# A change to a kernel

A Trainium2 kernel in raw Bass. Each change is traced through the code before it is run; then its result is given, and at the end why.

## The inputs

The reference program's inputs, by name, type and shape:

~~~text
x: float32 [64, 128, 384]
adj: int32 [64, 128, 128]
L0_gnn_W1: float32 [384, 384]
L0_gnn_b1: float32 [384]
L0_gnn_W2: float32 [384, 384]
L0_gnn_b2: float32 [384]
L0_gnn_W3: float32 [384, 384]
L0_gnn_b3: float32 [384]
L0_gnn_W4: float32 [384, 384]
L0_gnn_b4: float32 [384]
L0_ffn_weight_t: int8 [384, 384]
L0_ffn_bias: float32 [384]
~~~

## The kernel

This version passes the check below. Parts that the changes do not touch are left out, as marked.

~~~python
from contextlib import ExitStack
import concourse.bass as bass
from concourse import mybir
ALU = mybir.AluOpType
ACT = mybir.ActivationFunctionType
AX = mybir.AxisListType
F32 = mybir.dt.float32
F16 = mybir.dt.float16
BF16 = mybir.dt.bfloat16
I32 = mybir.dt.int32
U32 = mybir.dt.uint32
EPS = 1e-5
SCALE = 28.0
NEG = -1e9
KEEP = 3e38
ACT_SCALE = 0.02
EFF_SCALE = ACT_SCALE * 0.01
MAGIC = 1.5 * 2.0**23
XS = 16.0
PS = 4096.0
DIA, NOSELF, PRIOR = range(3)
BY_Y, BY_A, BY_V = range(3)
TINY = 1e-20
class Step:
    def __init__(self, eng, value, peeled):
        self.value = value
        self.peeled = peeled
        self.plus = {k: max(0, value + k) if peeled else value + k for k in (-2, -1, 0, 1, 2)}
        if not peeled:
            for k in self.plus:
                eng.compute_val(self.plus[k])
    def __add__(self, k):
        return self.plus[k]
    def __sub__(self, k):
        return self.plus[-k]
def build(nc, x, adj, W1, b1, W2, b2, W3, b3, W4, b4, Wq, bias, out):
    B, P, D = x.shape
    G = 4
    NG = B // G
    C = D // P
    Y2 = D + 1
    assert P == 128 and D % P == 0 and B % (2 * G) == 0 and D < 512
    with ExitStack() as ctx:
        def sb(name, shape, dt=F32):
            return ctx.enter_context(nc.sbuf_tensor(name, shape, dt))
        def sem(name):
            return ctx.enter_context(nc.semaphore(name))
        def sems(name, n):
            return [sem(f"{name}{i}") for i in range(n)]
        ps = ctx.enter_context(nc.psum_tensor("ps", [P, 8, 512], F32))
        ring_w = [ps[:, 4 + i, :] for i in range(4)]
        u_bank = [ps[:, i, :].bitcast(BF16) for i in (0, 1)]
        q_bank = [ps[:, i, :] for i in (2, 1, 3)]
        pt_bank = [ps[:, i, :] for i in (3, 0)]
        ft_bank = [ps[:, i, :].bitcast(F16) for i in (0, 2)]
        gt_bank = [ps[:, i, :] for i in (2, 1)]
        xt_bank = [ps[:, i, :] for i in (0, 1, 2)]
        s_bank = ps[:, 3, :]
        w_in = sb("w_in", [P, 4, C, D + 1])
        wq_in = sb("wq_in", [P, C, D // 4], I32)
        wq = sb("wq", [P, C, D], BF16)
        b9 = sb("b9", [3 * C, P])
        bcol = sb("bcol", [P, 3, C])
        brow = sb("brow", [P, 3, D])
        bwide = sb("bwide", [P, 2, C, P])
        w4t = sb("w4t", [P, C, D])
        a32 = sb("a32", [P, C, D + 1])
        c32 = sb("c32", [P, D + 1])
        c_col = sb("c_col", [P, C])
        c_diag = sb("c_diag", [P, C, P])
        b3w4 = sb("b3w4", [P, D])
        y32 = sb("y32", [P, C, 2 * D])
        a_hi = sb("a_hi", [P, C, D], F16)
        a_lo = sb("a_lo", [P, C, D], F16)
        yw_hi = sb("yw_hi", [P, C, 2 * D + 2], F16)
        yw_lo = sb("yw_lo", [P, C, 2 * D + 2], F16)
        ident = sb("ident", [P, P])
        ident16 = sb("ident16", [P, P], F16)
        identb = sb("identb", [P, P], BF16)
        wmax = sb("wmax", [P, 3 * C + 2])
        wmax_all = sb("wmax_all", [P, 3 * C + 2])
        top = sb("top", [P, 3])
        pow2 = sb("pow2", [P, 3])
# ... lines 84 to 87 left out
        c_s = sb("c_s", [P, C])
        k_att = sb("k_att", [P, 1])
        k_neg = sb("k_neg", [P, 1])
        neg_s = sb("neg_s", [P, 1])
        six_s = sb("six_s", [P, 1])
        k_out = sb("k_out", [P, 1])
        b34 = sb("b34", [P, D])
        mhalf = sb("mhalf", [P, G])
        x_t = sb("x_t", [P, 2, G, D])
        adj_t = sb("adj_t", [P, 2, G, P], I32)
        st1 = sb("st1", [P, G, 6])
        mv1 = sb("mv1", [P, G, 2])
        ve1 = sb("ve1", [P, G])
        rs1 = sb("rs1", [P, G])
        mr1 = sb("mr1", [P, G])
        nm1 = sb("nm1", [P, G])
        xn = sb("xn", [P, G, D])
        xb = sb("xb", [P, 2, G, D])
        xt_hi = sb("xt_hi", [P, 2, C, G * P], F16)
        xt_lo = sb("xt_lo", [P, 2, C, G * P], F16)
        q_hi = sb("q_hi", [P, C, G * P], F16)
        q_lo = sb("q_lo", [P, C, G * P], F16)
        y_hi = sb("y_hi", [P, 2, G, 2 * D + 2], F16)
        y_lo = sb("y_lo", [P, 2, G, 2 * D + 2], F16)
        keep0 = sb("keep0", [P, 2, G, P])
        keep1 = sb("keep1", [P, G, P])
        bound = sb("bound", [P, 2, G, P])
        masked = sb("masked", [P, 3, G, P])
        mx = sb("mx", [P, 2, G])
        mx_prior = sb("mx_prior", [P, G])
        rsum_hl = sb("rsum_hl", [P, G])
        r2 = sb("r2", [P, G])
        attmax = sb("attmax", [P, 2, G])
        ebias = sb("ebias", [P, 3, G])
        allm = sb("allm", [P, G])
        ex = sb("ex", [P, 3, G, P])
        esum = sb("esum", [P, 3, G])
        rsum = sb("rsum", [P, 3, G])
        rr = sb("rr", [P, G])
        u = sb("u", [P, G, P])
        fexp = sb("fexp", [P, G, P])
        f2 = sb("f2", [P, G, P])
        fsum = sb("fsum", [P, G])
        rf = sb("rf", [P, G])
        fn = sb("fn", [P, G, P])
        pn = sb("pn", [P, G, P])
        f_hl = sb("f_hl", [P, 2, G, P], F16)
        ft_hl = sb("ft_hl", [P, 2, G, P], F16)
        pt_hi = sb("pt_hi", [P, G * P], F16)
        pt_lo = sb("pt_lo", [P, G * P], F16)
        gt_hi = sb("gt_hi", [P, G * P], F16)
        gt_lo = sb("gt_lo", [P, G * P], F16)
        x1 = sb("x1", [P, 2, G, D])
        st2 = sb("st2", [P, G, 6])
        mv2 = sb("mv2", [P, G, 2])
        ve2 = sb("ve2", [P, G])
        rs2 = sb("rs2", [P, G])
# ... lines 145 to 148 left out
        flat_w = w_in[:].rearrange("p n c d -> p (n c d)")
        o_t = flat_w[:, 0:2 * G * D].rearrange("p (s g d) -> p s g d", s=2, g=G)
        v2 = flat_w[:, 2 * G * D:3 * G * D].rearrange("p (g d) -> p g d", g=G)
        w_loaded = sems("w_loaded", 2)
# ... lines 153 to 172 left out
        v_ready = sem("v_ready")
        scales_ready = sem("scales_ready")
        a_hi_ready = sem("a_hi_ready")
        a_ready = sem("a_ready")
        b34_ready = sem("b34_ready")
        x_loaded = sems("x_loaded", 2)
        adj_loaded = sems("adj_loaded", 2)
        stored = sems("stored", 2)
        st1_done, mv1_done, ve1_done, rs1_done, mr1_done, nm1_done = (
            sem(n) for n in ("st1_done", "mv1_done", "ve1_done", "rs1_done", "mr1_done", "nm1_done"))
        xn_done = sem("xn_done")
        xb_done = sem("xb_done")
        xt_ps = sems("xt_ps", C)
        xt_hi_done = sems("xt_hi_done", C)
        xt_lo_done = sems("xt_lo_done", C)
        y_ps = sems("y_ps", 2 * G)
        y_hi_done = sems("y_hi_done", 2 * G)
        y_lo_done = sems("y_lo_done", 2 * G)
        q_ps = sems("q_ps", C)
        q_hi_done = sems("q_hi_done", C)
        q_lo_done = sems("q_lo_done", C)
        s_ps = sem("s_ps")
        keep_done = sem("keep_done")
        bound_done = sem("bound_done")
        masked_done, mx_done, rhl_done, r2_done, attmax_done, ebias_done = (
            sem(n) for n in ("masked_done", "mx_done", "rhl_done", "r2_done", "attmax_done", "ebias_done"))
        scores_read = sem("scores_read")
        mx_prior_done = sem("mx_prior_done")
        pbias_done = sem("pbias_done")
        ex_done = sems("ex_done", 3)
        rsum_done = sem("rsum_done")
        rsum2_done = sem("rsum2_done")
        rr_done = sem("rr_done")
        u_done = sem("u_done")
        fexp_done = sem("fexp_done")
        f2_done = sem("f2_done")
        rf_done = sem("rf_done")
        fn_done = sem("fn_done")
        pn_done = sem("pn_done")
        f_hi_done = sem("f_hi_done")
        f_lo_done = sem("f_lo_done")
        pt_ps = sem("pt_ps")
        ft_ps = sem("ft_ps")
        pt_hi_done = sem("pt_hi_done")
        pt_lo_done = sem("pt_lo_done")
        ft_done = sem("ft_done")
        gt_ps = sem("gt_ps")
        gt_hi_done = sem("gt_hi_done")
        gt_lo_done = sem("gt_lo_done")
        o_ps = sems("o_ps", G)
# ... lines 223 to 232 left out
        z_ps = sems("z_ps", G)
        x1b_done = sem("x1b_done")
        out_done = sems("out_done", G)
        x_dram = x.rearrange("(k g) n d -> k n g d", g=G)
        adj_dram = adj.rearrange("(k g) n m -> k n g m", g=G)
        out_dram = out.rearrange("(k g) n d -> k n g d", g=G)
        def steps(eng, step):
            for t in range(4):
                step(Step(eng, t, True), t % 2, t >= 1, t >= 2)
            with eng.Fori(0, (NG - 6) // 2) as i:
                for half in (0, 1):
                    step(Step(eng, 2 * i + (4 + half), False), half, True, True)
            step(Step(eng, NG - 2, True), NG % 2, True, True)
        def last(eng):
            return [Step(eng, NG + k, True) for k in (-1, 0, 1)]
        def slot_count(t, half, ahead):
            odd = (half + ahead) % 2
            if t.peeled:
                return 16 * ((t.value + ahead - odd) // 2 + 1)
            return (t.value + (ahead - odd + 2)) * 8
        block = ctx.enter_context(nc.Block())
        @block.sync
        def _(sp):
            def load_x(t, half, ahead):
                g, slot = t.value + ahead, (half + ahead) % 2
                sp.dma_start(x_t[:, slot], x_dram[g] if isinstance(g, int) else
                             x_dram[bass.ds(g, 1)].rearrange("k n g d -> (k n) g d")
                             ).then_inc(x_loaded[slot], 16)
            def load_adj(t, half, ahead):
                g, slot = t.value + ahead, (half + ahead) % 2
                sp.dma_start(adj_t[:, slot], adj_dram[g] if isinstance(g, int) else
                             adj_dram[bass.ds(g, 1)].rearrange("k n g m -> (k n) g m")
                             ).then_inc(adj_loaded[slot], 16)
            def load(t, half, ahead):
                load_x(t, half, ahead)
                load_adj(t, half, ahead)
            def load_w(n, w):
                sp.dma_start(w_in[:, n, :, 0:D], w.rearrange("(c p) d -> p c d", p=P)
                             ).then_inc(w_loaded[n], 16)
# ... lines 272 to 279 left out
            for n, row in enumerate((b3, b4, bias)):
                sp.dma_start(brow[:, n, :], row.rearrange("(a d) -> a d", a=1).to_broadcast([P, D])
                             ).then_inc(b_loaded, 16)
            load(first, 0, 1)
            sp.dma_start(wq_in[:], Wq.rearrange("(c p) m -> p c m", p=P)).then_inc(wq_loaded, 16)
            def step(t, half, b, c):
                if not (t.peeled and t.value + 2 >= NG):
                    sp.wait_ge(xb_done, t + 1)
                    sp.wait_ge(keep_done, t + 1)
                    sp.wait_ge(masked_done, t + 1)
                    load(t, half, 2)
                if c:
# ... lines 292 to 294 left out
                    dst = out_dram[g] if isinstance(g, int) else \
                        out_dram[bass.ds(g, 1)].rearrange("k n g d -> (k n) g d")
                    sp.dma_start(dst, o_t[:, half]).then_inc(stored[half], 16)
            def finish():
                for g in (NG - 3, NG - 2):
                    for i in range(G):
                        sp.wait_ge(out_done[i], g + 1)
                    sp.dma_start(out_dram[g], o_t[:, g % 2]).then_inc(stored[g % 2], 16)
                for i in range(G):
                    sp.wait_ge(out_done[i], NG)
                    sp.dma_start(out_dram[NG - 1, :, i], o_t[:, 1, i]).then_inc(stored[1], 16)
                sp.wait_ge(stored[0], 16 * (NG // 2))
                sp.wait_ge(stored[1], 16 * (NG // 2 + G - 1))
# ... lines 308 to 310 left out
        def _(pe):
            def prep():
                bank = [0]
                def take():
                    i = bank[0]
                    if i >= 8:
                        pe.wait_ge(prep_sb, i - 7)
                    bank[0] += 1
                    return ps[:, i % 8, :]
                def summed(acc, width, stationary, moving):
                    for k in range(C):
                        mm = pe.matmul(acc[:, 0:width], stationary(k), moving(k),
                                       start=(k == 0), stop=(k == C - 1))
                    mm.then_inc(prep_pe, 1)
# ... lines 325 to 353 left out
            def product(acc, pairs, opens=True, closes=True):
                for n, (st, mv) in enumerate(pairs):
                    mm = pe.matmul(acc, st, mv, start=(opens and n == 0), stop=(closes and n == len(pairs) - 1))
                return mm
            def transpose_x(chunk):
                for i in range(G):
                    mm = pe.transpose(xt_bank[chunk][:, P * i:P * (i + 1)],
                                      xn[:, i, P * chunk:P * (chunk + 1)], ident[:])
                mm.then_inc(xt_ps[chunk], 1)
            def y_unit(half, n):
                i, second = divmod(n, 2)
                lo, hi = (D, D + Y2) if second else (0, D)
                cols, rows = slice(lo, hi), slice(P * i, P * (i + 1))
                pairs = []
                for k in range(C):
                    pairs += [(xt_hi[:, half, k, rows], yw_hi[:, k, cols]),
                              (xt_hi[:, half, k, rows], yw_lo[:, k, cols]),
                              (xt_lo[:, half, k, rows], yw_hi[:, k, cols])]
                product(ring_w[n % 4][:, 0:hi - lo], pairs).then_inc(y_ps[n], 1)
            def q_unit(half, j):
                cols = slice(P * j, P * (j + 1))
                pairs = []
                for k in range(C):
                    pairs += [(a_hi[:, k, cols], xt_hi[:, half, k, :]), (a_hi[:, k, cols], xt_lo[:, half, k, :]),
                              (a_lo[:, k, cols], xt_hi[:, half, k, :])]
                product(q_bank[j], pairs).then_inc(q_ps[j], 1)
            def z_unit(i):
                product(ring_w[i][:, 0:D], [(xqt[:, i, k, :], wq[:, k, :]) for k in range(C)]
                        ).then_inc(z_ps[i], 1)
            def o_pairs(half, i):
                rows = slice(P * i, P * (i + 1))
                ys = 1 - half
                one, two = slice(0, D), slice(D, 2 * D)
                return ([(ft_hl[:, 0, i, :], y_hi[:, ys, i, one]), (ft_hl[:, 0, i, :], y_lo[:, ys, i, one]),
                         (ft_hl[:, 1, i, :], y_hi[:, ys, i, one])],
                        [(gt_hi[:, rows], y_hi[:, ys, i, two]), (gt_hi[:, rows], y_lo[:, ys, i, two]),
                         (gt_lo[:, rows], y_hi[:, ys, i, two])])
            def o_unit(half, i):
                f_pairs, pf_pairs = o_pairs(half, i)
                product(ring_w[i][:, 0:D], f_pairs + pf_pairs).then_inc(o_ps[i], 1)
            def transposes_x(t, b):
                pe.wait_ge(xn_done, t + 2)
                pe.wait_ge(ft_done, t + 0)
                transpose_x(0)
                pe.wait_ge(q_lo_done[1], t + 1)
                transpose_x(1)
                if b:
                    pe.wait_ge(gt_lo_done, t + 0)
                else:
                    pe.wait_ge(q_lo_done[0], t + 1)
                transpose_x(2)
            def quantised_t(h):
                for i in range(2):
                    for k in range(C):
                        mm = pe.transpose(u_bank[h][:, P * (C * i + k):P * (C * i + k + 1)],
                                          xq[:, 2 * h + i, P * k:P * (k + 1)], identb[:])
                mm.then_inc(xqt_ps[h], 1)
            def p_t(t, late=0):
                pe.wait_ge(pn_done, t + 0)
                for i in range(G):
                    mm = pe.transpose(pt_bank[late][:, P * i:P * (i + 1)], pn[:, i, :], ident[:])
                mm.then_inc(pt_ps, 1)
            def f_t(t, late=0):
                pe.wait_ge(f_lo_done, t + 0)
                for h in range(2):
                    for i in range(G):
                        mm = pe.transpose(ft_bank[late][:, P * (G * h + i):P * (G * h + i + 1)],
                                          f_hl[:, h, i, :], ident16[:])
                mm.then_inc(ft_ps, 1)
            def pf_t(t, late=0):
                pe.wait_ge(pt_lo_done, t + 0)
                for i in range(G):
                    rows = slice(P * i, P * (i + 1))
                    mm = product(gt_bank[late][:, rows], [
                        (f_hl[:, 0, i, :], pt_hi[:, rows]), (f_hl[:, 0, i, :], pt_lo[:, rows]),
                        (f_hl[:, 1, i, :], pt_hi[:, rows])])
                mm.then_inc(gt_ps, 1)
            def scores(t, half):
                pe.wait_ge(q_lo_done[2], t + 1)
                for i in range(G):
                    rows = slice(P * i, P * (i + 1))
                    pairs = []
                    for k in range(C):
                        pairs += [(q_hi[:, k, rows], xt_hi[:, half, k, rows]),
                                  (q_hi[:, k, rows], xt_lo[:, half, k, rows]),
                                  (q_lo[:, k, rows], xt_hi[:, half, k, rows])]
                    mm = product(s_bank[:, rows], pairs)
                mm.then_inc(s_ps, 1)
# ... lines 442 to 468 left out
            def z_units(t, units):
                for n in units:
                    pe.wait_ge(xqt_done[n // 2], t - 1)
                    pe.wait_ge(y_lo_done[4 + n], t + 1)
                    z_unit(n)
            def o_units(t, half, c):
                pe.wait_ge(ft_done, t + 0)
                pe.wait_ge(gt_lo_done, t + 0)
                pe.wait_ge(y_lo_done[2 * G - 1], t + 0)
                for n in range(G):
                    if c:
                        pe.wait_ge(out_done[n], t - 1)
                    else:
                        pe.wait_ge(y_lo_done[4 + n], t + 1)
                    o_unit(half, n)
            def step(t, half, b, c):
# ... lines 485 to 489 left out
                if b:
                    pe.wait_ge(scores_read, t + 0)
                    p_t(t)
                    if c:
# ... lines 494 to 506 left out
            def finish():
# ... lines 508 to 510 left out
                q_unit(1, 1)
                pe.wait_ge(scores_read, t + 0)
                q_unit(1, 2)
                pe.wait_ge(xqt_done[0], t - 1)
# ... lines 515 to 557 left out
        def _(act):
# ... lines 559 to 561 left out
            def prep():
                n = [0]
                def copy(dst):
                    acc = ps[:, n[0] % 8, 0:dst.shape[-1]]
                    act.wait_ge(prep_pe, n[0] + 1)
                    n[0] += 1
                    nc.scalar.activation(dst, acc, ACT.Copy).then_inc(prep_sb, 1)
# ... lines 569 to 575 left out
                act.wait_ge(prep_pe, 2 * C + 1)
                nc.scalar.activation(w_in[:, 1, :, D], ps[:, 2 * C, C:2 * C], ACT.Copy)
                copy(bcol[:].rearrange("p n c -> p (n c)"))
                for i in range(C):
# ... lines 580 to 593 left out
                    wq_in[:].rearrange("p c d -> p (c d)").bitcast(mybir.dt.int8), ACT.Copy
                    ).then_inc(wq_ready, 1)
                act.wait_ge(scales_ready, 1)
                nc.scalar.activation(a_hi[:], a32[:, :, 0:D], ACT.Copy,
                                     scale=w_scale[:, BY_A:BY_A + 1]).then_inc(a_hi_ready, 1)
            def bounds(t, half):
                act.wait_ge(keep_done, t + 1)
                act.wait_ge(scores_read, t + 0)
                nc.scalar.activation(bound[:, 0], keep0[:, half], ACT.Identity, bias=neg_s[:], scale=KEEP)
                nc.scalar.activation(bound[:, 1], keep1[:], ACT.Identity, bias=neg_s[:],
                                     scale=KEEP).then_inc(bound_done, 1)
            def y_high(t, half, n):
                i, second = divmod(n, 2)
                lo, hi = (D, D + Y2) if second else (0, D)
                act.wait_ge(y_ps[n], t + 1)
                nc.scalar.activation(y_hi[:, half, i, lo:hi], ring_w[n % 4][:, 0:hi - lo],
                                     ACT.Copy).then_inc(y_hi_done[n], 1)
            def exps(t, kind):
                for i in range(G):
                    ins = nc.scalar.activation(ex[:, kind, i], masked[:, kind, i], ACT.Exp,
                                               bias=ebias[:, kind, i:i + 1], scale=k_att[:],
                                               accum_out=esum[:, kind, i:i + 1])
                ins.then_inc(ex_done[kind], 1)
            def exps_att(t, kind):
                act.wait_ge(ebias_done, t + 0)
                ex_used, esum_used = {DIA: (u_done, rsum2_done), NOSELF: (pn_done, rsum_done)}[kind]
                act.wait_ge(ex_used, t - 1)
                act.wait_ge(esum_used, t - 1)
                exps(t, kind)
            def xt_high(t, half):
                act.wait_ge(s_ps, t + 0)
                for k in range(C):
                    act.wait_ge(xt_ps[k], t + 2)
                    nc.scalar.activation(xt_hi[:, 1 - half, k, :], xt_bank[k], ACT.Copy
                                         ).then_inc(xt_hi_done[k], 1)
            def q_high(t, j):
                act.wait_ge(q_ps[j], t + 1)
                if j == 0:
                    act.wait_ge(s_ps, t + 0)
                nc.scalar.activation(q_hi[:, j, :], q_bank[j], ACT.Identity,
                                     bias=c_s[:, j:j + 1]).then_inc(q_hi_done[j], 1)
            def exp_fused(t):
                act.wait_ge(u_done, t + 0)
                act.wait_ge(rr_done, t + 0)
                act.wait_ge(f2_done, t - 1)
                for i in range(G):
                    ins = nc.scalar.activation(fexp[:, i], u[:, i], ACT.Exp, scale=rr[:, i:i + 1])
                ins.then_inc(fexp_done, 1)
            def exp_prior(t):
                act.wait_ge(pbias_done, t + 1)
                act.wait_ge(u_done, t + 0)
                act.wait_ge(rsum2_done, t + 0)
                exps(t, PRIOR)
            def norm50(half, graphs, closes=True):
                for i in graphs:
                    ins = nc.scalar.activation(v2[:, i], x1[:, half, i], ACT.Identity,
                                               bias=nm2[:, i:i + 1], scale=rs2[:, i:i + 1])
                if closes:
                    ins.then_inc(v2_done, 1)
            def quantised_sb(t):
                act.wait_ge(z_ps[G - 1], t - 2)
                for h in range(2):
                    act.wait_ge(xqt_ps[h], t - 1)
                    nc.scalar.activation(
                        xqt[:, 2 * h:2 * h + 2].rearrange("p g c m -> p (g c m)"),
                        u_bank[h][:, 0:2 * D], ACT.Copy).then_inc(xqt_done[h], 1)
            def f_high(t):
                act.wait_ge(fn_done, t + 0)
                act.wait_ge(gt_ps, t - 1)
                act.wait_ge(ft_ps, t - 1)
                nc.scalar.activation(f_hl[:, 0], fn[:], ACT.Copy, scale=PS).then_inc(f_hi_done, 1)
            def p_t_high(t, late=0):
                act.wait_ge(pt_ps, t + 0)
                nc.scalar.activation(pt_hi[:], pt_bank[late], ACT.Copy, scale=PS).then_inc(pt_hi_done, 1)
            def f_t_sb(t, late=0):
                act.wait_ge(ft_ps, t + 0)
                act.wait_ge(o_ps[G - 1], t - 1)
                nc.scalar.activation(ft_hl[:].rearrange("p h g m -> p (h g m)"),
                                     ft_bank[late], ACT.Copy).then_inc(ft_done, 1)
            def pf_t_high(t, late=0):
                act.wait_ge(gt_ps, t + 0)
                nc.scalar.activation(gt_hi[:], gt_bank[late], ACT.Copy, scale=1.0 / PS
                                     ).then_inc(gt_hi_done, 1)
            def to_q0(t, half, b, c):
# ... lines 678 to 685 left out
                if b:
                    exps_att(t, DIA)
                y_high(t, half, 3)
                y_high(t, half, 4)
                if b:
                    exps_att(t, NOSELF)
                y_high(t, half, 5)
                if b:
# ... lines 694 to 702 left out
            def step(t, half, b, c):
                to_q0(t, half, b, c)
                if b:
                    p_t_high(t)
                    f_t_sb(t)
                q_high(t, 1)
                if b:
                    pf_t_high(t)
                q_high(t, 2)
                xt_high(t, half)
                exp_prior(t)
# ... lines 714 to 743 left out
        def _(dve):
            chained = [0]
            def chain(ins):
                chained[0] += 1
                ins.then_inc(prep_chain, 1)
                dve.wait_ge(prep_chain, chained[0])
            def stats1(t, half, ahead, i):
                if i == 0:
                    dve.wait_ge(nm1_done, t + ahead)
                    dve.wait_ge(x_loaded[(half + ahead) % 2], slot_count(t, half, ahead))
                ins = nc.vector.bn_stats(st1[:, i], x_t[:, (half + ahead) % 2, i])
                if i == G - 1:
                    ins.then_inc(st1_done, 1)
            def means1(t, ahead):
                dve.wait_ge(ident_ready, 1)
                dve.wait_ge(st1_done, t + (ahead + 1))
                for i in range(G):
                    ins = nc.vector.bn_aggr(mv1[:, i], st1[:, i])
                ins.then_inc(mv1_done, 1)
            def keeps(t, half):
                dve.wait_ge(adj_loaded[half], slot_count(t, half, 0))
                dve.wait_ge(bound_done, t + 0)
                nc.vector.tensor_scalar(keep0[:, half], adj_t[:, half], 0.0, None, ALU.not_equal)
                nc.vector.tensor_scalar(keep1[:], adj_t[:, half], 1.0, None, ALU.not_equal
                                        ).then_inc(keep_done, 1)
            def prep():
                chain(nc.vector.memset(mhalf[:], -0.5))
                def greatest(n, src):
                    return nc.vector.tensor_reduce(wmax[:, n:n + 1], src, AX.X, ALU.max,
                                                   apply_absolute_value=True)
# ... lines 774 to 777 left out
                for n, src in enumerate((0, 2)):
                    nc.vector.tensor_copy(bwide[:, n], bcol[:, src].rearrange("p (c o) -> p c o", o=1)
                                          .to_broadcast([P, C, P])).then_inc(bwide_ready, 1)
                first = Step(dve, 0, True)
                for i in range(G):
                    stats1(first, 0, 0, i)
                means1(first, 0)
                for i in range(C):
                    dve.wait_ge(prep_sb, 2 + 2 * C + i)
                    ins = greatest(C + i, y32[:, i, D:2 * D])
                ins.then_inc(y_max_ready, 1)
                def scales(lo, hi):
                    chain(nc.vector.tensor_scalar(top[:, lo:hi], top[:, lo:hi], TINY, None, ALU.max))
                    chain(nc.vector.tensor_scalar(pow2[:, lo:hi].bitcast(U32), top[:, lo:hi].bitcast(U32),
                                                  0x7F800000, None, ALU.bitwise_and))
                    chain(nc.vector.reciprocal(rpow2[:, lo:hi], pow2[:, lo:hi]))
                    return nc.vector.tensor_scalar(w_scale[:, lo:hi], rpow2[:, lo:hi], 4.0, None, ALU.mult)
                dve.wait_ge(y_max_shared, 1)
                chain(nc.vector.tensor_reduce(top[:, BY_Y:BY_Y + 1], wmax_all[:, 0:2 * C], AX.X, ALU.max))
                scales(BY_Y, BY_Y + 1).then_inc(y_scale_ready, 1)
                for i in range(C):
                    dve.wait_ge(yw_hi_ready, i + 1)
                    ins = nc.vector.scalar_tensor_tensor(
                        yw_lo[:, i, 0:2 * D], y32[:, i], w_scale[:, BY_Y:BY_Y + 1], yw_hi[:, i, 0:2 * D],
                        ALU.mult, ALU.subtract)
                ins.then_inc(yw_ready, 1)
                for i in range(C):
                    dve.wait_ge(prep_sb, 2 + 3 * C + i)
# ... lines 806 to 811 left out
                nc.vector.tensor_copy(top[:, BY_V:BY_V + 1], wmax_all[:, 3 * C + 1:3 * C + 2])
                chain(nc.vector.tensor_reduce(top[:, BY_A:BY_A + 1], wmax_all[:, 2 * C:3 * C + 1], AX.X,
                                              ALU.max))
                chain(scales(BY_A, BY_V + 1))
                pow_a, rpow_a = pow2[:, BY_A:BY_A + 1], rpow2[:, BY_A:BY_A + 1]
                scale_a, scale_v = w_scale[:, BY_A:BY_A + 1], w_scale[:, BY_V:BY_V + 1]
                chain(nc.vector.tensor_scalar(yw_hi[:, :, 2 * D], a32[:, :, D], scale_v, None, ALU.mult))
                nc.vector.scalar_tensor_tensor(yw_lo[:, :, 2 * D], a32[:, :, D], scale_v,
                                               yw_hi[:, :, 2 * D], ALU.mult, ALU.subtract
                                               ).then_inc(v_ready, 1)
                chain(nc.vector.tensor_tensor(c_diag[:], c32[:, 0:D].rearrange("p (c m) -> p c m", c=C),
                                              ident[:].rearrange("p (o m) -> p o m", o=1)
                                              .to_broadcast([P, C, P]), ALU.mult))
                chain(nc.vector.tensor_reduce(c_col[:], c_diag[:], AX.X, ALU.add))
                units = SCALE * XS * XS * 4.0
                nc.vector.tensor_scalar(r_k[:], pow2[:, BY_V:BY_V + 1], XS / units, None, ALU.mult)
                nc.vector.tensor_scalar(k_att[:], pow_a, 1.0 / units, None, ALU.mult)
                nc.vector.tensor_scalar(k_neg[:], pow_a, -1.0 / units, None, ALU.mult)
                nc.vector.tensor_scalar(neg_s[:], rpow_a, NEG * units, None, ALU.mult)
                nc.vector.tensor_scalar(six_s[:], rpow_a, 6.0 * units, None, ALU.mult)
                nc.vector.tensor_scalar(k_out[:], pow2[:, BY_Y:BY_Y + 1], 1.0 / (4.0 * XS * PS), None, ALU.mult)
# ... lines 833 to 836 left out
                dve.wait_ge(b_loaded, 16 * 3)
                chain(nc.vector.tensor_tensor(b34[:], b3w4[:], brow[:, 0, :], ALU.add))
                nc.vector.tensor_tensor(b34[:], b34[:], brow[:, 1, :], ALU.add).then_inc(b34_ready, 1)
                dve.wait_ge(scales_ready, 1)
            def a_low():
                dve.wait_ge(a_hi_ready, 1)
                nc.vector.scalar_tensor_tensor(a_lo[:], a32[:, :, 0:D], w_scale[:, BY_A:BY_A + 1], a_hi[:],
                                               ALU.mult, ALU.subtract).then_inc(a_ready, 1)
            def y_low(t, half, n):
                i, second = divmod(n, 2)
                lo, hi = (D, D + Y2) if second else (0, D)
                dve.wait_ge(y_hi_done[n], t + 1)
                nc.vector.tensor_tensor(y_lo[:, half, i, lo:hi], ring_w[n % 4][:, 0:hi - lo],
                                        y_hi[:, half, i, lo:hi], ALU.subtract).then_inc(y_lo_done[n], 1)
            def final(t, half, n):
                dve.wait_ge(z_ps[n], t - 1)
                nc.vector.scalar_tensor_tensor(o_t[:, half, n], ring_w[n][:, 0:D], EFF_SCALE,
                                               o_t[:, half, n], ALU.mult, ALU.add).then_inc(out_done[n], 1)
            def x1_rows(t, half, n):
                dve.wait_ge(o_ps[n], t + 0)
                nc.vector.scalar_tensor_tensor(x1[:, 1 - half, n], ring_w[n][:, 0:D], k_out[:],
                                               xb[:, 1 - half, n], ALU.mult, ALU.add).then_inc(x1_done[n], 1)
            def row_stats(t, prev, n, closes=False):
                dve.wait_ge(x1_done[n], t + 0)
                ins = nc.vector.bn_stats(st2[:, n], x1[:, prev, n])
                if closes:
                    ins.then_inc(st2_done, 1)
            def q_low(t, j):
                dve.wait_ge(q_hi_done[j], t + 1)
                nc.vector.scalar_tensor_tensor(q_lo[:, j, :], q_bank[j], c_s[:, j:j + 1],
                                               q_hi[:, j, :], ALU.add, ALU.subtract).then_inc(q_lo_done[j], 1)
            def xt_low(t, half):
                for k in range(C):
                    dve.wait_ge(xt_hi_done[k], t + 2)
                    nc.vector.tensor_tensor(xt_lo[:, 1 - half, k, :], xt_bank[k],
                                            xt_hi[:, 1 - half, k, :], ALU.subtract
                                            ).then_inc(xt_lo_done[k], 1)
            def row_terms(t, prev):
                dve.wait_ge(ebias_done, t - 1)
                nc.vector.tensor_tensor(rsum_hl[:], y_hi[:, prev, :, 2 * D], y_lo[:, prev, :, 2 * D],
                                        ALU.add).then_inc(rhl_done, 1)
                dve.wait_ge(rhl_done, t + 0)
                nc.vector.scalar_tensor_tensor(r2[:], rsum_hl[:], r_k[:], beta_s[:].to_broadcast([P, G]),
                                               ALU.mult, ALU.add).then_inc(r2_done, 1)
            def masked_scores(t, prev, between=None):
                row_terms(t, prev)
                dve.wait_ge(s_ps, t + 0)
                dve.wait_ge(ex_done[DIA], t - 1)
                dve.wait_ge(ex_done[NOSELF], t - 1)
                sc = s_bank.rearrange("p (g m) -> p g m", g=G)
                nc.vector.tensor_tensor(masked[:, DIA], sc, bound[:, 0], ALU.min)
                nc.vector.tensor_tensor(masked[:, NOSELF], sc, bound[:, 1], ALU.min
                                        ).then_inc(scores_read, 1)
                if between:
                    between()
                dve.wait_ge(scores_read, t + 0)
                nc.vector.tensor_reduce(mx[:], masked[:, DIA:NOSELF + 1], AX.X, ALU.max).then_inc(mx_done, 1)
                dve.wait_ge(r2_done, t + 0)
                dve.wait_ge(mx_done, t + 0)
                r2_twice = r2[:].rearrange("p (o g) -> p o g", o=1).to_broadcast([P, 2, G])
                nc.vector.scalar_tensor_tensor(attmax[:], mx[:], k_att[:], r2_twice, ALU.mult, ALU.add
                                               ).then_inc(attmax_done, 1)
                dve.wait_ge(attmax_done, t + 0)
                nc.vector.tensor_tensor(ebias[:, DIA:NOSELF + 1], r2_twice, attmax[:], ALU.subtract
                                        ).then_inc(ebias_done, 1)
            def prior(t, half):
                dve.wait_ge(bound_done, t + 1)
                dve.wait_ge(ex_done[PRIOR], t + 0)
                nc.vector.scalar_tensor_tensor(masked[:, PRIOR], adj_t[:, half], six_s[:], bound[:, 0],
                                               ALU.mult, ALU.min).then_inc(masked_done, 1)
                dve.wait_ge(masked_done, t + 1)
                nc.vector.tensor_reduce(mx_prior[:], masked[:, PRIOR], AX.X, ALU.max
                                        ).then_inc(mx_prior_done, 1)
                dve.wait_ge(mx_prior_done, t + 1)
                nc.vector.tensor_tensor(allm[:], mx_prior[:], neg_s[:].to_broadcast([P, G]), ALU.is_le)
                nc.vector.tensor_tensor(ebias[:, PRIOR], mx_prior[:], k_neg[:].to_broadcast([P, G]), ALU.mult
                                        ).then_inc(pbias_done, 1)
            def clip(graphs):
                lo, hi = graphs
                nc.vector.tensor_scalar(v2[:, lo:hi], v2[:, lo:hi], 127.0, -128.0, ALU.min, ALU.max
                                        ).then_inc(vc_done, 1)
            def quantise(graphs):
                lo, hi = graphs
                nc.vector.tensor_scalar(xq[:, lo:hi], v2[:, lo:hi], MAGIC, -MAGIC, ALU.add, ALU.add
                                        ).then_inc(xq_done, 1)
            def sums_dia_prior(t):
                dve.wait_ge(ex_done[DIA], t + 0)
                dve.wait_ge(ex_done[PRIOR], t + 0)
                dve.wait_ge(fexp_done, t - 1)
                nc.vector.reciprocal(rsum[:, DIA], esum[:, DIA])
                nc.vector.reciprocal(rsum[:, PRIOR], esum[:, PRIOR]).then_inc(rsum2_done, 1)
            def sums_product(t):
                dve.wait_ge(rsum2_done, t + 0)
                nc.vector.tensor_tensor(rr[:], rsum[:, DIA], rsum[:, PRIOR], ALU.mult).then_inc(rr_done, 1)
            def sums_noself(t):
                dve.wait_ge(ex_done[NOSELF], t + 0)
                dve.wait_ge(pn_done, t - 1)
                nc.vector.reciprocal(rsum[:, NOSELF], esum[:, NOSELF]).then_inc(rsum_done, 1)
            def fusion(t, prev):
                dve.wait_ge(fexp_done, t + 0)
                dve.wait_ge(fn_done, t - 1)
                for i in range(G):
                    ins = nc.vector.scalar_tensor_tensor(f2[:, i], keep0[:, prev, i], allm[:, i:i + 1],
                                                         fexp[:, i], ALU.max, ALU.mult,
                                                         accum_out=fsum[:, i:i + 1])
                ins.then_inc(f2_done, 1)
                dve.wait_ge(f2_done, t + 0)
                nc.vector.reciprocal(rf[:], fsum[:]).then_inc(rf_done, 1)
            def f_low(t):
                dve.wait_ge(f_hi_done, t + 0)
                nc.vector.scalar_tensor_tensor(f_hl[:, 1], fn[:], PS, f_hl[:, 0], ALU.mult,
                                               ALU.subtract).then_inc(f_lo_done, 1)
            def p_t_low(t, late=0):
                dve.wait_ge(pt_hi_done, t + 0)
                nc.vector.scalar_tensor_tensor(pt_lo[:], pt_bank[late], PS, pt_hi[:], ALU.mult,
                                               ALU.subtract).then_inc(pt_lo_done, 1)
            def pf_t_low(t, late=0):
                dve.wait_ge(gt_hi_done, t + 0)
                nc.vector.scalar_tensor_tensor(gt_lo[:], gt_bank[late], 1.0 / PS, gt_hi[:], ALU.mult,
                                               ALU.subtract).then_inc(gt_lo_done, 1)
            def means2(count, graphs):
                dve.wait_ge(ident_ready, 1)
                dve.wait_ge(st2_done, count)
                for i in graphs:
                    ins = nc.vector.bn_aggr(mv2[:, i], st2[:, i])
                ins.then_inc(mv2_done, 1)
            def to_q0(t, half, b, c, ahead):
                prev = 1 - half
# ... lines 965 to 1005 left out
            def step(t, half, b, c):
                prev = 1 - half
                to_q0(t, half, b, c, True)
                if c:
                    dve.wait_ge(x1b_done, t - 1)
                    final(t, half, 0)
                    final(t, half, 1)
# ... lines 1013 to 1023 left out
                if b:
                    dve.wait_ge(xb_done, t + 0)
                    dve.wait_ge(ve2_done, t - 1)
                    dve.wait_ge(mr2_done, t - 1)
# ... lines 1028 to 1036 left out
            def finish():
# ... lines 1038 to 1042 left out
                p_t_low(t, 1)
                dve.wait_ge(x1b_done, t - 1)
                masked_scores(t1, 1, lambda: pf_t_low(t, 1))
                dve.wait_ge(xb_done, t + 0)
                dve.wait_ge(ve2_done, t - 1)
                dve.wait_ge(mr2_done, t - 1)
# ... lines 1049 to 1067 left out
                pf_t_low(t1, 1)
                dve.wait_ge(xb_done, t1 + 0)
                dve.wait_ge(ve2_done, t1 - 1)
                dve.wait_ge(mr2_done, t1 - 1)
# ... lines 1072 to 1086 left out
                for h in range(2):
# ... lines 1088 to 1091 left out
                    quantise((2 * h, 2 * h + 2))
                    dve.wait_ge(x1b_done, t1 - 1)
                    final(t1, 0, 2 * h)
                    final(t1, 0, 2 * h + 1)
                for n in range(G):
                    dve.wait_ge(x1b_done, t2 - 1 + n // 2)
                    final(t2, 1, n)
            prep()
            steps(dve, step)
            finish()
        @block.gpsimd
        def _(pool):
            nc.gpsimd.memset(ident[:], 0.0).then_inc(ident_zero, 1)
            pool.wait_ge(ident_zero, 1)
            nc.gpsimd.affine_select(out=ident[:], in_=ident[:], compare_op=ALU.not_equal, fill=1.0, base=0,
                                    pattern=[[-1, P]], channel_multiplier=1).then_inc(ident_ready, 1)
            def norm_coefficients(mv, ve, rs, mr, nm, mv_done, ve_done, rs_done, mr_done, nm_done, scale,
                                  count, graphs=(0, G)):
                cols = slice(*graphs)
                pool.wait_ge(ident_ready, 1)
                pool.wait_ge(mv_done, count)
                nc.gpsimd.tensor_scalar(ve[:, cols], mv[:, cols, 1], scale**-2, EPS * scale**-2, ALU.mult, ALU.add
                                        ).then_inc(ve_done, 1)
                pool.wait_ge(ve_done, count)
                nc.gpsimd.tensor_tensor(rs[:, cols], ve[:, cols], mhalf[:, cols], ALU.pow).then_inc(rs_done, 1)
                pool.wait_ge(rs_done, count)
                nc.gpsimd.tensor_tensor(mr[:, cols], mv[:, cols, 0], rs[:, cols], ALU.mult).then_inc(mr_done, 1)
                pool.wait_ge(ident_ready, 1)
                pool.wait_ge(mr_done, count)
                nc.gpsimd.tensor_scalar(nm[:, cols], mr[:, cols], -1.0, 0.0, ALU.mult, ALU.add).then_inc(nm_done, 1)
            def coefficients1(t, ahead):
                norm_coefficients(mv1, ve1, rs1, mr1, nm1, mv1_done, ve1_done, rs1_done, mr1_done, nm1_done, XS,
                                  t + (ahead + 1))
            def normalise(t, half, ahead):
                pool.wait_ge(ident_ready, 1)
                pool.wait_ge(nm1_done, t + (ahead + 1))
                for k in range(C):
                    pool.wait_ge(xt_ps[k], t + ahead)
                for i in range(G):
                    ins = nc.gpsimd.tensor_scalar(xn[:, i], x_t[:, (half + ahead) % 2, i], rs1[:, i:i + 1],
                                                  nm1[:, i:i + 1], ALU.mult, ALU.add)
                ins.then_inc(xn_done, 1)
            def coefficients2(t, count, graphs):
                pool.wait_ge(ident_ready, 1)
                pool.wait_ge(v2_done, t - 2)
                norm_coefficients(mv2, ve2, rs2, mr2, nm2, mv2_done, ve2_done, rs2_done, mr2_done, nm2_done,
                                  1.0 / ACT_SCALE, count, graphs)
            def x1_bias(half, graphs):
                lo, hi = graphs
                nc.gpsimd.tensor_tensor(
                    o_t[:, half, lo:hi], x1[:, half, lo:hi], brow[:, 2, :].rearrange("p (o d) -> p o d", o=1)
                    .to_broadcast([P, hi - lo, D]), ALU.add).then_inc(x1b_done, 1)
            def exps_product(t):
                pool.wait_ge(ex_done[DIA], t + 0)
                pool.wait_ge(ex_done[PRIOR], t + 0)
                pool.wait_ge(fexp_done, t - 1)
                nc.gpsimd.tensor_tensor(u[:], ex[:, DIA], ex[:, PRIOR], ALU.mult).then_inc(u_done, 1)
            def p_norm(t):
                pool.wait_ge(rsum_done, t + 0)
                pool.wait_ge(pt_ps, t - 1)
                nc.gpsimd.tensor_tensor(pn[:], ex[:, NOSELF], rsum[:, NOSELF].rearrange("p (g o) -> p g o", o=1)
                                        .to_broadcast([P, G, P]), ALU.mult).then_inc(pn_done, 1)
            def f_norm(t):
                pool.wait_ge(rf_done, t + 0)
                pool.wait_ge(f_lo_done, t - 1)
                nc.gpsimd.tensor_tensor(fn[:], f2[:], rf[:].rearrange("p (g o) -> p g o", o=1)
                                        .to_broadcast([P, G, P]), ALU.mult).then_inc(fn_done, 1)
            def x_bias(t, half):
                for n in range(G):
                    pool.wait_ge(x1_done[n], t - 1)
                nc.gpsimd.tensor_tensor(
                    xb[:, half], x_t[:, half], b34[:].rearrange("p (o d) -> p o d", o=1)
                    .to_broadcast([P, G, D]), ALU.add).then_inc(xb_done, 1)
            def to_f(t, half, b, c):
                if c:
                    coefficients2(t, t - 1, (0, G))
                    if not (t.peeled and t.value < 4):
                        pool.wait_ge(stored[half], slot_count(t, half, -4))
                    x1_bias(half, (0, G))
                if b:
                    exps_product(t)
                    p_norm(t)
                    f_norm(t)
            def step(t, half, b, c):
                to_f(t, half, b, c)
                coefficients1(t, 1)
                normalise(t, half, 1)
                x_bias(t, half)
            def finish():
                t, t1, t2 = last(pool)
                to_f(t, 1, True, True)
                x_bias(t, 1)
                exps_product(t1)
                p_norm(t1)
                coefficients2(t1, t1 - 1, (0, G))
                f_norm(t1)
                pool.wait_ge(stored[0], slot_count(t1, 0, -4))
# ... lines 1189 to 1196 left out
            pool.wait_ge(y_max_ready, 1)
            nc.gpsimd.partition_all_reduce(wmax_all[:, 0:2 * C], wmax[:, 0:2 * C], P,
                                           bass.bass_isa.ReduceOp.max).then_inc(y_max_shared, 1)
            normalise(Step(pool, 0, True), 0, 0)
            pool.wait_ge(a_max_ready, 1)
            nc.gpsimd.partition_all_reduce(wmax_all[:, 2 * C:], wmax[:, 2 * C:], P,
                                           bass.bass_isa.ReduceOp.max).then_inc(a_max_shared, 1)
            pool.wait_ge(b34_ready, 1)
            steps(pool, step)
            finish()
_INS = ['x', 'adj', 'L0_gnn_W1', 'L0_gnn_b1', 'L0_gnn_W2', 'L0_gnn_b2', 'L0_gnn_W3', 'L0_gnn_b3',
        'L0_gnn_W4', 'L0_gnn_b4', 'L0_ffn_weight_t', 'L0_ffn_bias']
def kernel(**inputs):
# ... lines 1210 to 1214 left out
    for name in _INS:
# ... lines 1216 to 1219 left out
        args.append(nc.dram_tensor(name, a.shape, mybir.dt.from_np(a.dtype), kind="ExternalInput").ap())
    args.append(nc.dram_tensor("out", arrays["x"].shape, F32, kind="ExternalOutput").ap())
# ... lines 1222 to 1225 left out
~~~

## The check

Each version is built for the chip and then run in the instruction-level simulator with its race detector on. The run must end, and the outputs must be finite and agree with the reference within bounds. A version can fail by a data race, a semaphore race, a deadlock, NaN or inf, wrong values, a read of memory that it has not written, or a refusal by the build. The simulator fills memory that was never written with NaN and refuses most reads of bytes that still belong to an earlier tile.

## Change 1, to the kernel above

~~~diff
--- before.py
+++ after.py
@@ -56,6 +56,10 @@
         gt_bank = [ps[:, i, :] for i in (2, 1)]
         xt_bank = [ps[:, i, :] for i in (0, 1, 2)]
         s_bank = ps[:, 3, :]
+        spare = ps[:, 4, 400:512]
+        mx = spare[:, 0:2 * G].rearrange("p (k g) -> p k g", k=2)
+        attmax = spare[:, 2 * G:4 * G].rearrange("p (k g) -> p k g", k=2)
+        mx_prior = spare[:, 4 * G:5 * G]
         w_in = sb("w_in", [P, 4, C, D + 1])
         wq_in = sb("wq_in", [P, C, D // 4], I32)
         wq = sb("wq", [P, C, D], BF16)
@@ -113,11 +117,8 @@
         keep1 = sb("keep1", [P, G, P])
         bound = sb("bound", [P, 2, G, P])
         masked = sb("masked", [P, 3, G, P])
-        mx = sb("mx", [P, 2, G])
-        mx_prior = sb("mx_prior", [P, G])
         rsum_hl = sb("rsum_hl", [P, G])
         r2 = sb("r2", [P, G])
-        attmax = sb("attmax", [P, 2, G])
         ebias = sb("ebias", [P, 3, G])
         allm = sb("allm", [P, G])
         ex = sb("ex", [P, 3, G, P])
@@ -890,14 +891,14 @@
                 if between:
                     between()
                 dve.wait_ge(scores_read, t + 0)
-                nc.vector.tensor_reduce(mx[:], masked[:, DIA:NOSELF + 1], AX.X, ALU.max).then_inc(mx_done, 1)
+                nc.vector.tensor_reduce(mx, masked[:, DIA:NOSELF + 1], AX.X, ALU.max).then_inc(mx_done, 1)
                 dve.wait_ge(r2_done, t + 0)
                 dve.wait_ge(mx_done, t + 0)
                 r2_twice = r2[:].rearrange("p (o g) -> p o g", o=1).to_broadcast([P, 2, G])
-                nc.vector.scalar_tensor_tensor(attmax[:], mx[:], k_att[:], r2_twice, ALU.mult, ALU.add
+                nc.vector.scalar_tensor_tensor(attmax, mx, k_att[:], r2_twice, ALU.mult, ALU.add
                                                ).then_inc(attmax_done, 1)
                 dve.wait_ge(attmax_done, t + 0)
-                nc.vector.tensor_tensor(ebias[:, DIA:NOSELF + 1], r2_twice, attmax[:], ALU.subtract
+                nc.vector.tensor_tensor(ebias[:, DIA:NOSELF + 1], r2_twice, attmax, ALU.subtract
                                         ).then_inc(ebias_done, 1)
             def prior(t, half):
                 dve.wait_ge(bound_done, t + 1)
@@ -905,11 +906,11 @@
                 nc.vector.scalar_tensor_tensor(masked[:, PRIOR], adj_t[:, half], six_s[:], bound[:, 0],
                                                ALU.mult, ALU.min).then_inc(masked_done, 1)
                 dve.wait_ge(masked_done, t + 1)
-                nc.vector.tensor_reduce(mx_prior[:], masked[:, PRIOR], AX.X, ALU.max
+                nc.vector.tensor_reduce(mx_prior, masked[:, PRIOR], AX.X, ALU.max
                                         ).then_inc(mx_prior_done, 1)
                 dve.wait_ge(mx_prior_done, t + 1)
-                nc.vector.tensor_tensor(allm[:], mx_prior[:], neg_s[:].to_broadcast([P, G]), ALU.is_le)
-                nc.vector.tensor_tensor(ebias[:, PRIOR], mx_prior[:], k_neg[:].to_broadcast([P, G]), ALU.mult
+                nc.vector.tensor_tensor(allm[:], mx_prior, neg_s[:].to_broadcast([P, G]), ALU.is_le)
+                nc.vector.tensor_tensor(ebias[:, PRIOR], mx_prior, k_neg[:].to_broadcast([P, G]), ALU.mult
                                         ).then_inc(pbias_done, 1)
             def clip(graphs):
                 lo, hi = graphs
@@ -1137,15 +1138,16 @@
                 norm_coefficients(mv2, ve2, rs2, mr2, nm2, mv2_done, ve2_done, rs2_done, mr2_done, nm2_done,
                                   1.0 / ACT_SCALE, count, graphs)
             def x1_bias(half, graphs):
-                lo, hi = graphs
-                nc.gpsimd.tensor_tensor(
-                    o_t[:, half, lo:hi], x1[:, half, lo:hi], brow[:, 2, :].rearrange("p (o d) -> p o d", o=1)
-                    .to_broadcast([P, hi - lo, D]), ALU.add).then_inc(x1b_done, 1)
+                for i in range(*graphs):
+                    ins = nc.gpsimd.tensor_tensor(o_t[:, half, i], x1[:, half, i], brow[:, 2, :], ALU.add)
+                ins.then_inc(x1b_done, 1)
             def exps_product(t):
                 pool.wait_ge(ex_done[DIA], t + 0)
                 pool.wait_ge(ex_done[PRIOR], t + 0)
                 pool.wait_ge(fexp_done, t - 1)
-                nc.gpsimd.tensor_tensor(u[:], ex[:, DIA], ex[:, PRIOR], ALU.mult).then_inc(u_done, 1)
+                for i in range(G):
+                    ins = nc.gpsimd.tensor_tensor(u[:, i], ex[:, DIA, i], ex[:, PRIOR, i], ALU.mult)
+                ins.then_inc(u_done, 1)
             def p_norm(t):
                 pool.wait_ge(rsum_done, t + 0)
                 pool.wait_ge(pt_ps, t - 1)
@@ -1159,9 +1161,9 @@
             def x_bias(t, half):
                 for n in range(G):
                     pool.wait_ge(x1_done[n], t - 1)
-                nc.gpsimd.tensor_tensor(
-                    xb[:, half], x_t[:, half], b34[:].rearrange("p (o d) -> p o d", o=1)
-                    .to_broadcast([P, G, D]), ALU.add).then_inc(xb_done, 1)
+                for i in range(G):
+                    ins = nc.gpsimd.tensor_tensor(xb[:, half, i], x_t[:, half, i], b34[:], ALU.add)
+                ins.then_inc(xb_done, 1)
             def to_f(t, half, b, c):
                 if c:
                     coefficients2(t, t - 1, (0, G))
~~~

### Trace

1. Hunks in order.
   - Setup: adds `spare = ps[:, 4, 400:512]` with `mx` at columns 400 to 407, `attmax` at 408 to 415 and `mx_prior` at 416 to 419, all fp32 in PSUM bank 4.
   - Buffers: removes the three SBUF tensors of those names.
   - `masked_scores`: the reduction writes PSUM `mx`. The next instruction reads `mx` and writes `attmax`. The subtraction into `ebias` reads `attmax`.
   - `prior`: the reduction writes `mx_prior`. `allm` and `ebias[:, PRIOR]` read it.
   - `x1_bias`: one Pool instruction becomes one per graph, into `o_t`. `x1b_done` stays on the last.
   - `exps_product`: four instructions into `u`, with `u_done` on the last.
   - `x_bias`: four instructions into `xb`, with `xb_done` on the last.

2. Do the new columns overlap matmul data? The assertion requires `D < 512` and D a multiple of 128. The widest ring use is `D + Y2 - D = D + 1` columns. The half-bank test `u_bank[h][:, 0:2 * D]` with C transposes of 128 columns for each of 2 graphs gives 2*C*128 = 2D. `c_diag` and the stacked banks `q_bank = (2, 1, 3)` and `xt_bank = (0, 1, 2)` have three entries indexed by C chunks, so C = 3 and D = 384. The ring then uses columns 0 to 384 of bank 4. The spare columns begin at 400. Bytes do not overlap in the steady loop. The eight-bank preparation ring comes before the first uses by its consumers, and its widths are partly left out.

3. Are the operands legal? Vector may read PSUM and may write 4-byte data there; these are fp32. `scalar_tensor_tensor(attmax, mx, k_att[:], r2_twice, ...)` has one PSUM tensor input, and `r2_twice` is SBUF. The subtraction has `r2_twice` in SBUF and `attmax` in PSUM. In `prior`, `neg_s` and `k_neg` are SBUF. No instruction has two PSUM tensor inputs. Pool does not name any of the moved tensors on a printed line. Shapes stay `[P, 2, G]` and `[P, G]`. These accesses are legal as operands.

4. Is each value written before it is read? `mx` is written by the reduction that increments `mx_done`, and `dve.wait_ge(mx_done, t + 0)` precedes its reader. `attmax_done` and `mx_prior_done` do the same for the others. A matmul with its start flag clears bits over the bank but leaves unaddressed data alone, so the numbers in columns 400 and up survive if accesses do not coincide.

5. Who else uses bank 4? `ring_w[0]` is `ps[:, 4, :]`. TensorE writes it in `y_unit` for n = 0 and n = 4, in `z_unit(0)` and in `o_unit(half, 0)`. ScalarE reads it in `y_high` for n = 0 and 4. Vector reads it in `y_low`, `final` and `x1_rows` for row 0. Every one covers all four quadrants. The Trainium skill's PSUM page states that accesses by two engines to the same bank and quadrant at the same time collide even at disjoint columns. So the separation found in step 2 does not settle the matter; every bank 4 access by another engine must be ordered with the `mx`, `attmax` and `mx_prior` accesses.

6. Is the `mx` write ordered with `o_unit(half, 0)`? The printed part of the Vector `finish` issues `masked_scores(t1, 1, lambda: pf_t_low(t, 1))`, with `t` = NG - 1 and `t1` = NG. Inside it, `between()` runs `pf_t_low`, whose instruction raises `gt_lo_done` to NG - 1. Then follows `dve.wait_ge(scores_read, t + 0)` and the reduction into `mx` in bank 4, then the `attmax` write and its read. On TensorE, `o_units(t, half, c)` waits for `ft_done`, `gt_lo_done` at t, `y_lo_done[2 * G - 1]` at t and then, if `c`, for `out_done[0]` at t - 1, otherwise for `y_lo_done[4]` at t + 1. For t = NG - 1 the `gt_lo_done` wait is met by the increment just before the `mx` reduction. None of these waits names `mx_done`, `attmax_done` or `ebias_done`. The exact place of the call in TensorE's `finish` is left out, but the waits the helper carries leave `o_unit` for row 0 free to write bank 4 while Vector writes `mx`.

7. Could `out_done[0]` order it? `final(t, half, 0)` is the producer. Where `c` is true, the value wanted is t - 1 = NG - 2, a count for an earlier group; in the loop step `final(t, half, 0)` is issued right after `to_q0`. It guards the ring row's old contents and says nothing about a reduction issued after `pf_t_low`. The question stays open in the kernel's disfavour.

8. Is a middle trip better? Take t = 4. `exps_att(4)` waits `ebias_done` at 4 and sits between `y_high(t, half, n)` calls, so the attention maxima of count 4 are made while the y units of the same step are in progress. TensorE's y units for n = 0 and 4 write bank 4, and ScalarE's `y_high` waits only `y_ps[n]` at t + 1 before reading it. `y_high(t, half, 4)` stands between `exps_att(t, DIA)` and `exps_att(t, NOSELF)`. No printed wait in `y_high` names `mx_done` or `attmax_done`. The Vector order inside `to_q0` is left out, so only this much is claimed: `ebias_done` orders ScalarE after the `attmax` read of this trip, but nothing printed ties y unit 0 or its read to the reduction.

9. And `prior`? Its three accesses to bank 4 wait on `bound_done`, `ex_done[PRIOR]`, `masked_done` and `mx_prior_done`. None names `ring_w[0]`; where ScalarE calls `bounds`, which raises `bound_done`, is left out. In the reverse direction, `z_units` waits `xqt_done` and `y_lo_done[4 + n]`, neither produced after `mx_prior` is read. Its call position is left out; it is a second possible conflict.

10. Do the Pool loops break an order? `x1_bias` writes four disjoint rows, each reading `x1` and `brow`, and each core handles its own 16 partitions in order. Core k reaches the last instruction only after its share of the first three, so completion of the last on all eight cores covers them. `exps_product` and `x_bias` follow the same count: one increment per group, as before. The waits before each are untouched: `ex_done`, `fexp_done`, and `x1_done` for each n. The step count of `xb_done`, `u_done` and `x1b_done` therefore agrees with their waiters. Operands are SBUF only. These close.

11. Weighing. No new wait exists, so deadlock has no source. Values, shapes and operand rules hold. The moved statistics share bank 4 with ring row 0, and the `mx` reduction after `pf_t_low` has no order against `o_unit` for row 0, whose last condition is that very `pf_t_low`. The forecast is an unordered PSUM bank conflict between Vector and TensorE, reported as a data race.

Verdict before the run: it fails with a data race (chance of passing: 8 in 100).

### Result

The version failed with a data race.

~~~text
PsumBankConflict: PSUM bank conflict (core 0): DVE WRITE(ps) and the earlier PE WRITE(ps) both use PSUM bank 4, partitions 0-31, and nothing orders them: the earlier instruction is PE instruction #211 and engine DVE is only synchronized with PE instructions through #202.
Prior Instruction I-449 :  PE Matmult out=[dt.float32@ps_set+2048:[[4096, 128], [1, 384]]] in=[dt.float16@yw_hi_set+1540:[[2310, 128], [1, 384]], dt.float16@xt_lo_set+2560:[[3072, 128], [1, 128]]] start_tensor_calc=False stop_tensor_calc=True tile_size=(128, 128) tile_position=(0, 0)  update:S[y_ps0]++1
Current Instruction I-3258 : DVE TensorReduce wait:S[scores_read]>=1 out=[dt.float32@ps_set+2448:[[4096, 128], [1, 8]]] in=[dt.float32@masked_set:[[1536, 128], [128, 8], [1, 128]]] op=AluOpType.max axis=AxisListType.X  update:S[mx_done]++1
~~~

## Trying a fix

Steps 5 and 8 found it: the PE matmul updating `y_ps0` is #211, DVE is synchronized through #202, and the `mx` reduction at byte 2448 lies in bank 4. Bank 3 through `scores_read` can supply order; `mx_prior` also lies in bank 4 and has no printed bank guard.

~~~diff
--- before.py
+++ after.py
@@ -57,8 +57,7 @@
         xt_bank = [ps[:, i, :] for i in (0, 1, 2)]
         s_bank = ps[:, 3, :]
-        spare = ps[:, 4, 400:512]
+        spare = s_bank[:, 0:4 * G]
         mx = spare[:, 0:2 * G].rearrange("p (k g) -> p k g", k=2)
         attmax = spare[:, 2 * G:4 * G].rearrange("p (k g) -> p k g", k=2)
-        mx_prior = spare[:, 4 * G:5 * G]
         w_in = sb("w_in", [P, 4, C, D + 1])
         wq_in = sb("wq_in", [P, C, D // 4], I32)
@@ -118,4 +117,5 @@
         bound = sb("bound", [P, 2, G, P])
         masked = sb("masked", [P, 3, G, P])
+        mx_prior = sb("mx_prior", [P, G])[:]
         rsum_hl = sb("rsum_hl", [P, G])
         r2 = sb("r2", [P, G])
@@ -199,4 +199,5 @@
             sem(n) for n in ("masked_done", "mx_done", "rhl_done", "r2_done", "attmax_done", "ebias_done"))
         scores_read = sem("scores_read")
+        capped_done = sem("capped_done")
         mx_prior_done = sem("mx_prior_done")
         pbias_done = sem("pbias_done")
@@ -618,4 +619,5 @@
             def exps_att(t, kind):
                 act.wait_ge(ebias_done, t + 0)
+                act.wait_ge(scores_read, t + 0)
                 ex_used, esum_used = {DIA: (u_done, rsum2_done), NOSELF: (pn_done, rsum_done)}[kind]
                 act.wait_ge(ex_used, t - 1)
@@ -875,4 +877,5 @@
             def row_terms(t, prev):
                 dve.wait_ge(ebias_done, t - 1)
+                dve.wait_ge(scores_read, t - 1)
                 nc.vector.tensor_tensor(rsum_hl[:], y_hi[:, prev, :, 2 * D], y_lo[:, prev, :, 2 * D],
                                         ALU.add).then_inc(rhl_done, 1)
@@ -888,8 +891,6 @@
                 nc.vector.tensor_tensor(masked[:, DIA], sc, bound[:, 0], ALU.min)
                 nc.vector.tensor_tensor(masked[:, NOSELF], sc, bound[:, 1], ALU.min
-                                        ).then_inc(scores_read, 1)
-                if between:
-                    between()
-                dve.wait_ge(scores_read, t + 0)
+                                        ).then_inc(capped_done, 1)
+                dve.wait_ge(capped_done, t + 0)
                 nc.vector.tensor_reduce(mx, masked[:, DIA:NOSELF + 1], AX.X, ALU.max).then_inc(mx_done, 1)
                 dve.wait_ge(r2_done, t + 0)
@@ -899,6 +900,10 @@
                                                ).then_inc(attmax_done, 1)
                 dve.wait_ge(attmax_done, t + 0)
-                nc.vector.tensor_tensor(ebias[:, DIA:NOSELF + 1], r2_twice, attmax, ALU.subtract
+                nc.vector.tensor_tensor(ebias[:, DIA], r2[:], attmax[:, 0], ALU.subtract
                                         ).then_inc(ebias_done, 1)
+                nc.vector.tensor_tensor(ebias[:, NOSELF], r2[:], attmax[:, 1], ALU.subtract
+                                        ).then_inc(scores_read, 1)
+                if between:
+                    between()
             def prior(t, half):
                 dve.wait_ge(bound_done, t + 1)
~~~

`s_ps` opens bank 3 to Vector, and `scores_read` now follows the last `attmax` read, so the next TensorE write comes after it. `capped_done` guards `masked`; ScalarE waits for both bias halves. Running `between()` after the statistics adds no new cycle, since they need no later outside work. The risks are one more semaphore, a left-out reader that waits only for `ebias_done`, and left-out users of bank 3. The chance is good. Chance of passing: 84 in 100.

The patched version passed the check.

The run confirms that `mx` and `attmax` are ordered in bank 3 on the simulated path; it was not run on a chip. This cures the fault. "byte 2448" is false: 2448 is an fp32 element offset, bank 4 plus 400. Given up are `mx_prior` in PSUM, an earlier release of bank 3, and `between()` before the reduction. No run tested the move of `between()` alone.

## Why change 1 failed

The rule is the PSUM page's in the Trainium skill: two engines must not use one bank and quadrant at once, whatever the columns. Before the change `mx`, `attmax` and `mx_prior` lay in SBUF, so Vector's statistics touched no PSUM bank and needed no order against `y_unit`. A chip would be harmed whenever the two writes overlap: the page gives a collision error and mostly dropped Vector writes.

The trace in hindsight. The forecast was right. Step 5 decided it, by the bank and quadrant rule; step 8 named the reported pair, y unit 0 against the reduction, though at t = 4 where the message shows t = 1.

Steps 6, 7 and 11 rested the verdict on `o_unit` row 0 in the partly left-out `finish`, a pair that no run reported. Step 7 dismissed `out_done[0]` without support. In Vector's `finish`, `dve.wait_ge(x1b_done, t - 1)`, which the printed calls of `final` also have before them, stands directly before `masked_scores(t1, ...)`, and the calls of `final` for `t` are left out. If they follow the reduction, a wait for `out_done[0]` at t - 1 would order `o_unit` row 0 after the `mx` and `attmax` accesses, but `o_units` makes that wait only with `c` true and `finish` calls it with `c` false, so the claim of no order in steps 6 and 11 stands. Step 9's "neither produced after `mx_prior` is read" rests on left-out call positions.

Step 2 has one column too many: only odd y units are `D + 1` wide, and bank 4 takes units 0 and 4, so the ring uses its columns 0 to 383. The message shows the 384 columns of y unit 0 and settles the doubt in step 8. The patched version cannot have either suspected conflict in bank 4, since no statistic remains there.

To carry over. When a small buffer moves into unused columns of a PSUM bank, check that every other engine's access to that bank and quadrant is ordered with each new read and write, since disjoint columns do not help. If it shares a bank that a semaphore releases, check that the increment comes after its last access.
